# Order of the routing matmuls (rank products and gate logits) within the TensorE turn of the chunk pipeline

A Trainium2 kernel in raw Bass, reviewed for correctness before it was run.

## The reference

~~~python
import numpy as np
import jax
import jax.numpy as jnp
def _softmax(x, axis=-1):
    return jax.nn.softmax(x, axis=axis)
def _gelu(x):
    return jax.nn.gelu(x, approximate=True)
def _silu(x):
    return jax.nn.silu(x)
def _sigmoid(x):
    return jax.nn.sigmoid(x)
def _layernorm(x, axis=-1, eps=1e-05):
    m = jnp.mean(x, axis=axis, keepdims=True)
    v = jnp.var(x, axis=axis, keepdims=True)
    return (x - m) / jnp.sqrt(v + eps)
def _scatter_add(tgt, idx, src, axis=0):
    return tgt.at[idx].add(src)
def _segment_sum(src, seg, n):
    return jax.ops.segment_sum(src, seg, n)
kernel_name = 'mk_adj_ffn_d1_adj_r2_c44228'
def setup_inputs(seed: int=0):
    np.random.seed(seed)
    _w = jnp.asarray
    def _rec_inputs():
        import jax
        import jax.numpy as jnp
        _gk = jax.random.key(seed)
        x = -0.0001546 + 1 * jax.random.normal(jax.random.fold_in(_gk, 1), (128, 128, 128), jnp.float32)
        _a = jax.random.bernoulli(jax.random.fold_in(_gk, 2), 0.125, (128, 128))
        _a = jnp.logical_or(_a, jnp.swapaxes(_a, -1, -2))
        _a = jnp.logical_or(_a, jnp.eye(128, dtype=bool))
        _af = _a.astype(jnp.float32)
        _af = _af * jax.random.uniform(jax.random.fold_in(_gk, 3), (128, 128), jnp.float32, 0.05, 0.999927)
        adj = _af
        return (x, adj)
    x, adj = _rec_inputs()
    def _L0_gnn_setup():
        import jax, jax.numpy as jnp
        import numpy as np
        B, N, D = (2048, 128, 128)
        key = jax.random.key(seed)
        ks = jax.random.split(key, 6)
        return {'label': jax.random.normal(ks[0], (B, N, D), dtype=jnp.float32), 'adj_in': jax.random.uniform(ks[1], (N, N), dtype=jnp.float32), 'adj_out': jax.random.uniform(ks[2], (N, N), dtype=jnp.float32), 'edge_bias': jnp.zeros((N, D), dtype=jnp.float32), 'gate_weight': jax.random.normal(ks[3], (D, 1), dtype=jnp.float32) * (6.0 / (D + 1)) ** 0.5, 'bias_gate': jnp.zeros((N, 1), dtype=jnp.float32), 'out_edge_bias': jnp.zeros((N, D), dtype=jnp.float32), 'out_gate_weight': jax.random.normal(ks[4], (D, 1), dtype=jnp.float32) * (6.0 / (D + 1)) ** 0.5, 'out_bias_gate': jnp.zeros((N, 1), dtype=jnp.float32), 'loop_gate': jax.random.normal(ks[5], (D, 1), dtype=jnp.float32) * (6.0 / (D + 1)) ** 0.5}
    _L0_gnn_all = _L0_gnn_setup()
    _L0_gnn_in = {k: v for k, v in _L0_gnn_all.items() if k in ('edge_bias', 'gate_weight', 'bias_gate', 'out_edge_bias', 'out_gate_weight', 'out_bias_gate', 'loop_gate')}
    del _L0_gnn_all
    def _L0_ffn_setup():
        import jax, jax.numpy as jnp
        import numpy as np
        TOP_K = 2
        key = jax.random.key(seed)
        ks = jax.random.split(key, 4)
        B, L, D, H, E = (8, 2048, 128, 512, 8)
        s = 0.02
        return {'x': jax.random.normal(ks[0], (B, L, D), jnp.float32), 'Wg': jax.random.normal(ks[1], (D, E), jnp.float32) * s, 'bg': jnp.zeros((E,), jnp.float32), 'W1': jax.random.normal(ks[2], (E, D, H), jnp.float32) * s, 'b1': jnp.zeros((E, H), jnp.float32), 'W2': jax.random.normal(ks[3], (E, H, D), jnp.float32) * s, 'b2': jnp.zeros((E, D), jnp.float32)}
    _L0_ffn_all = _L0_ffn_setup()
    _L0_ffn_in = {k: v for k, v in _L0_ffn_all.items() if k in ('Wg', 'bg', 'W1', 'b1', 'W2', 'b2')}
    del _L0_ffn_all
    return {'x': x, 'adj': adj, 'L0_gnn_edge_bias': _L0_gnn_in['edge_bias'], 'L0_gnn_gate_weight': _L0_gnn_in['gate_weight'], 'L0_gnn_bias_gate': _L0_gnn_in['bias_gate'], 'L0_gnn_out_edge_bias': _L0_gnn_in['out_edge_bias'], 'L0_gnn_out_gate_weight': _L0_gnn_in['out_gate_weight'], 'L0_gnn_out_bias_gate': _L0_gnn_in['out_bias_gate'], 'L0_gnn_loop_gate': _L0_gnn_in['loop_gate'], 'L0_ffn_Wg': _L0_ffn_in['Wg'], 'L0_ffn_bg': _L0_ffn_in['bg'], 'L0_ffn_W1': _L0_ffn_in['W1'], 'L0_ffn_b1': _L0_ffn_in['b1'], 'L0_ffn_W2': _L0_ffn_in['W2'], 'L0_ffn_b2': _L0_ffn_in['b2']}
def reference(x, adj, L0_gnn_edge_bias, L0_gnn_gate_weight, L0_gnn_bias_gate, L0_gnn_out_edge_bias, L0_gnn_out_gate_weight, L0_gnn_out_bias_gate, L0_gnn_loop_gate, L0_ffn_Wg, L0_ffn_bg, L0_ffn_W1, L0_ffn_b1, L0_ffn_W2, L0_ffn_b2):
    import jax
    import jax.numpy as jnp
    def _L0_gnn_ref(label, adj_in, adj_out, edge_bias, gate_weight, bias_gate, out_edge_bias, out_gate_weight, out_bias_gate, loop_gate):
        import jax, jax.numpy as jnp
        import numpy as np
        B, N, D = (2048, 128, 128)
        h = label
        origin = jax.lax.stop_gradient(jnp.where(adj_in <= 0, adj_in, 1.0))
        h_in = jnp.einsum('mn,bnd->bmd', origin * adj_in, h)
        in_gate = jnp.einsum('bnd,do->bno', h, gate_weight) + bias_gate
        msg_in = (h_in + edge_bias) * jax.nn.sigmoid(in_gate)
        h_out = jnp.einsum('mn,bnd->bmd', origin.T * adj_out, h)
        out_gate = jnp.einsum('bnd,do->bno', h, out_gate_weight) + out_bias_gate
        msg_out = (h_out + out_edge_bias) * jax.nn.sigmoid(out_gate)
        lp_gate = jnp.einsum('bnd,do->bno', h, loop_gate)
        msg_loop = h * jax.nn.sigmoid(lp_gate)
        return jax.nn.relu(msg_in + msg_out + msg_loop)
    def _L0_ffn_ref(x, Wg, bg, W1, b1, W2, b2):
        import jax, jax.numpy as jnp
        import numpy as np
        TOP_K = 2
        B, L, D = x.shape
        E = W1.shape[0]
        xf = x.reshape(-1, D)
        gate_logits = xf @ Wg + bg
        top_w, top_i = jax.lax.top_k(gate_logits, TOP_K)
        top_w = jax.nn.softmax(top_w, axis=-1)
        w_dense = jnp.sum(jax.nn.one_hot(top_i, E, dtype=xf.dtype) * top_w[..., None], axis=1)
        out = jnp.zeros_like(xf)
        for e in range(E):
            h = jax.nn.gelu(xf @ W1[e] + b1[e], approximate=False)
            out = out + w_dense[:, e:e + 1] * (h @ W2[e] + b2[e])
        return out.reshape(B, L, D)
    x = x + _L0_gnn_ref(_layernorm(x, axis=-1), adj, adj, L0_gnn_edge_bias, L0_gnn_gate_weight, L0_gnn_bias_gate, L0_gnn_out_edge_bias, L0_gnn_out_gate_weight, L0_gnn_out_bias_gate, L0_gnn_loop_gate)
    x = x + _L0_ffn_ref(_layernorm(x, axis=-1), L0_ffn_Wg, L0_ffn_bg, L0_ffn_W1, L0_ffn_b1, L0_ffn_W2, L0_ffn_b2)
    return x
_drawn_inputs = setup_inputs
def setup_inputs(seed=0):
    import zlib
    import numpy as np
    out = dict(_drawn_inputs(seed))
    spreads = {'L0_gnn_edge_bias': (0.0, 0.555),
     'L0_gnn_bias_gate': (0.0, 0.628),
     'L0_gnn_out_edge_bias': (0.0, 0.557),
     'L0_gnn_out_bias_gate': (0.0, 0.628),
     'L0_ffn_bg': (0.0, 0.554),
     'L0_ffn_b1': (0.0, 0.8),
     'L0_ffn_b2': (0.0, 0.351)}
    factors = {'L0_ffn_W1': 4.59, 'L0_ffn_W2': 4.187}
    for name, (base, spread) in spreads.items():
        noise = np.random.default_rng([zlib.crc32(name.encode()), seed]).standard_normal(out[name].shape)
        drawn = base * np.exp(spread * noise) if base else spread * noise
        out[name] = jnp.asarray(drawn.astype(out[name].dtype))
    for name, factor in factors.items():
        out[name] = (out[name] * factor).astype(out[name].dtype)
    return out
~~~

## The kernel before

This version passed the check below.

Parts that the change does not touch are left out, as marked.

~~~python
from contextlib import ExitStack
import concourse.bass as bass
from concourse import mybir
F32 = mybir.dt.float32
F32R = mybir.dt.float32r
BF16 = mybir.dt.bfloat16
I32 = mybir.dt.int32
U32 = mybir.dt.uint32
ALU = mybir.AluOpType
ACT = mybir.ActivationFunctionType
AX_X = mybir.AxisListType.X
P = 128
G = 8
E = 8
EPS = 1e-5
RSQRT_SEED = float(0x5F3759DF)
TILE = 256
BLK = TILE // P
ROW = 2 * P + 4
W_AT, NEXT_AT, TOKEN_AT = 2 * P, 2 * P + 2, 2 * P + 3
PASSES = 2
NREG = PASSES * E
BIG = float(1 << 23)
class Turn:
    def __init__(self, group, step, unroll, total):
        self.group, self.step, self.unroll, self.total = group, step, unroll, total
        self.index = group * unroll + step
    def back(self, n):
        return Turn(self.group, self.step - n, self.unroll, self.total)
    def on(self, n):
# ... lines 31 to 56 left out
def program(nc, x, x_turned, adj, edges, gate_weights, gate_biases, Wg, bg, W1, W2, biases, out):
    N, NB, D = x.shape
    H = W1.shape[2]
    assert N == P and D == P and NB % (4 * G) == 0 and W1.shape[1] == E
    FC = H // P
    CHUNKS = NB // G
    TOKENS = NB * N
    NU = TOKENS // TILE + E - 2
    UNITS = PASSES * NU
    HIGH = (E - 2) * TOKENS
    NROWS = 2 * (E - 1) * TOKENS + 2 * TILE
    UA, UT = 4, 16
    WR, GR, AHEAD = 3, 16, 4
    HB = 2 * H + FC
    EARLY = [2 * AHEAD, 3 * AHEAD]
    IN, BACK = 3, 2
    LATE = 1
    PART = CHUNKS - 4
    FIRST, HEAD = CHUNKS // 2, 16
    HEAD_AT, HEAD_OWN = 2 * PASSES + 1, 2 * PASSES + 2
    POINTS = 8
    RING = 5
    assert CHUNKS % UA == 0 and E == 8 and NU <= P and 16 * NROWS < 1 << 24
    LAG = 6
    TURNS = CHUNKS + LAG
    BLANK = NROWS - 2 * TILE
    ALL = 48 * (UNITS // 48 + 1)
# ... lines 84 to 91 left out
    w_dram = nc.dram_tensor("w_split", (E, 2, P, HB), F32).ap()
    rows = nc.dram_tensor("rows", (NROWS, ROW), F32).ap()
    out_rows = out.rearrange("b n d -> (b n) d")
    with ExitStack() as ctx:
        def sb(name, shape, dt=F32):
            return ctx.enter_context(nc.sbuf_tensor(name, list(shape), dt))
        def sem(name):
            return ctx.enter_context(nc.semaphore(name))
        bank = ctx.enter_context(nc.psum_tensor("bank", [P, 8, 512], F32))
# ... lines 101 to 231 left out
        TABLE_AT, ENDS_AT = 7, (9, 11)
# ... lines 233 to 316 left out
        N_CONST = 19
        block = ctx.enter_context(nc.Block())
        @block.sync
        def _(sp):
            def load_x(t):
                if t.real:
                    wait_turn(sp, s_x1, 1, t.back(4), 1)
                    b = t.index * G
                    sp.dma_start(xs[:, t.slot(4)], x[:, bass.ds(b, G), :]).then_inc(s_x[t.slot(4)], 16)
# ... lines 326 to 383 left out
            MOST = 16 * BLANK + 2 * E - 1
# ... lines 385 to 467 left out
        def _(pool):
# ... lines 469 to 526 left out
            def scatter(t):
                second = t.index >= NU
                if 0 <= t.index - 3 < NU:
                    landed(t.back(3))
                wait_turn(pool, s_done, 1, t, 1)
                g = t.slot(GR)
# ... lines 533 to 543 left out
        def _(act):
# ... lines 545 to 604 left out
            def turn(t):
                norm1(t.back(1), t)
                gates(t.back(1))
                times_in(t.back(2), [1])
                loop_terms(t.back(2), 0)
                norm2(t.back(4), t)
                loop_terms(t.back(2), 1)
                times_in(t.back(1), [0])
                copy_t(t.back(4), s_h2t_ps, s_h2t, h2T, s_logit)
                row_weights(t.back(5))
            act.wait_ge(s_const, N_CONST)
            act.activation(warm[:], start_f[:], ACT.Sigmoid)
# ... lines 617 to 659 left out
        def _(dve):
# ... lines 661 to 746 left out
            def turn(t, before_):
                one, mid, two, rt_, pl = t, t.back(2), t.back(3), t.back(5), t.back(LAG)
                norms = one.real or two.real
                own.sync(before_)
# ... lines 751 to 1029 left out
                first, rows_of, seg, lim, at, start = (unit_at_[:, i] for i in range(6))
                if step == 0:
                    dve.wait_ge(s_totread, 1)
                    own(dve.tensor_scalar(cls_i[:, 1], cls_i[:, 0], TILE.bit_length() - 1, None, ALU.logical_shift_right))
                    own(dve.tensor_copy(dcnt[:, :, 0:1], cnt[:, :, 0:1]))
                    own(dve.tensor_tensor(dcnt[:, :, 1:E], cnt[:, :, 1:E], cnt[:, :, 0:E - 1], ALU.subtract))
                    own(dve.tensor_scalar(node_q[:], node_f[:], -float(HEAD), None, ALU.add))
                if step == 1:
                    own(dve.tensor_copy(base_t, cls_i[:, 1]))
                    own(dve.tensor_scalar(row_of[:, :, 0], node_q[:], float(TILE), None, ALU.mult))
                if step == 2:
                    own(dve.tensor_tensor(tiles, base_t, taken[:], ALU.subtract))
                if step == 3:
                    own(dve.tensor_tensor_scan(upto.rearrange("p k e -> p (k e)"), keep_c[:].rearrange("p k e -> p (k e)"),
                                               tiles.rearrange("p k e -> p (k e)"), 0.0, ALU.mult, ALU.add))
                if step == 4:
                    own(dve.tensor_tensor(base, upto, tiles, ALU.subtract))
                    own(dve.tensor_scalar(last_unit[:], upto[:, :, E - 1], -1.0, None, ALU.add))
                    own(dve.tensor_scalar(blank_units[:], upto[:, 1, E - 1:E], -1.0, float(NU), ALU.mult, ALU.add))
                if step == 5:
                    own(dve.tensor_tensor(base_t, base, taken[:], ALU.subtract))
                    own(dve.tensor_scalar(node_to[:, :, 0], node_q[:], last_unit[:, 0:1], None, ALU.min))
                    own(dve.tensor_scalar(row_of[:, :, 1], node_f[:], blank_units[:], float(TILE), ALU.subtract, ALU.mult))
                    own(dve.tensor_scalar(node_to[:, :, 1], node_f[:], blank_units[:], last_unit[:, 1:2], ALU.subtract, ALU.min))
                if step == 6:
                    own(dve.tensor_scalar(base_row[:], base_t, float(TILE), None, ALU.mult))
                    own(dve.tensor_tensor(node_to[:, :, 1], node_to[:, :, 1], node_least[:], ALU.max))
                    own(dve.tensor_scalar(blank_seg[:], row_of[:, 0:2, 1], 0.0, BIG, ALU.is_lt, ALU.mult))
                    own(dve.tensor_scalar(blank_row[:], row_of[:, 0:2, 1], 0.0, float(BLANK) + 7 / 16, ALU.is_lt, ALU.mult))
                    own(dve.tensor_scalar(is_unit[:], row_of[:, 0, 1:2], 0.0, None, ALU.is_ge))
                if step == 7:
                    own(dve.tensor_copy(base_d[:, :, 0:1], base_row[:, :, 0:1]))
                    own(dve.tensor_tensor(base_d[:, :, 1:E], base_row[:, :, 1:E], base_row[:, :, 0:E - 1], ALU.subtract))
                    for i in range(3):
                        own(dve.tensor_tensor(begun[:, i], base, node_to[:, i].unsqueeze(2).to_broadcast([P, PASSES, E]), ALU.is_le))
                if step == 8:
                    own(dve.tensor_reduce(expert[:], begun[:], AX_X, ALU.add))
                    own(dve.scalar_tensor_tensor(out=from_unit[:], in0=base[:, 0], scalar=float(HEAD), in1=begun[:, 0, 1],
                                                 op0=ALU.add, op1=ALU.mult))
                    for i in range(2):
                        own(dve.tensor_tensor(at_unit[:, 0, i], begun[:, i], base_d[:], ALU.mult))
                        own(dve.tensor_tensor(at_unit[:, 1, i], begun[:, i], dcnt, ALU.mult))
                if step == 9:
                    own(dve.tensor_tensor(change[:], expert[:, 2], held_by[:], ALU.max))
                    own(dve.tensor_reduce(first, at_unit[:, 0], AX_X, ALU.add))
                    own(dve.tensor_reduce(rows_of, at_unit[:, 1], AX_X, ALU.add))
                    own(dve.tensor_reduce(need[:], from_unit[:], AX_X, ALU.max))
                    own(dve.scalar_tensor_tensor(out=start, in0=expert[:, 0:2], scalar=float(TOKENS),
                                                 in1=start_f[:].unsqueeze(1).to_broadcast([P, 2, PASSES]), op0=ALU.mult, op1=ALU.add))
                if step == 10:
                    own(dve.tensor_tensor(change[:], change[:], expert[:, 0], ALU.not_equal))
                    own(dve.tensor_tensor(seg, row_of[:, 0:2], first, ALU.subtract))
                    own(dve.tensor_scalar(lim, rows_of, -float(TILE), 0.0, ALU.add, ALU.max))
                    own(dve.tensor_tensor(start[:, :, 1], start[:, :, 1], blank_row[:], ALU.max))
                if step == 11:
                    own(dve.scalar_tensor_tensor(out=new[:], in0=change[:], scalar=-float(E), in1=expert[:, 0], op0=ALU.mult, op1=ALU.add))
                    own(dve.scalar_tensor_tensor(out=at, in0=seg, scalar=0.0, in1=lim, op0=ALU.max, op1=ALU.min))
                    own(dve.tensor_copy(seg_far[:, 0:1], seg[:, 0, 0:1]))
                    own(dve.tensor_tensor(seg_far[:, 1:2], seg[:, 0, 1:2], blank_seg[:, 0:1], ALU.add))
                if step == 12:
                    own(dve.tensor_tensor(start, start, at, ALU.add))
                    own(dve.tensor_tensor(ends[:, 0], seg_far[:], at[:, 0], ALU.subtract))
                    own(dve.tensor_tensor(ends[:, 1], rows_of[:, 0], at[:, 0], ALU.subtract))
                if step == 13:
                    dve.scalar_tensor_tensor(out=code[:, 0:PASSES], in0=start[:, 1], scalar=16.0, in1=new[:],
                                             op0=ALU.mult, op1=ALU.add).then_inc(s_code, 1)
                    dve.tensor_scalar(code[:, PASSES:2 * PASSES], start[:, 0], 16.0, None, ALU.mult).then_inc(s_code, 1)
                    dve.tensor_scalar(code[:, 2 * PASSES:2 * PASSES + 1], need[:], is_unit[:], 1.0, ALU.mult, ALU.add).then_inc(s_code, 1)
                if step == 14:
                    for k in range(PASSES):
                        dve.tensor_copy(ends_rep[:, :, k], ends[:, :, k].unsqueeze(2).to_broadcast([P, 2, P])).then_inc(s_ends, 1)
            def table_in():
                dve.wait_ge(s_tab_ps, 1)
                dve.tensor_copy(table[:], ps_table).then_inc(s_tab, 1)
            def skips_in(k):
                skips = skip[:].rearrange("p (k t) j -> p j k t", k=PASSES)[:, :, k]
                dve.wait_ge(s_ends_ps, k + 1)
                for j in range(BLK):
                    own(dve.tensor_scalar(skips[:, j], ps_ends[k][:, 1, 0:NU], slot_f[:, j:j + 1], None, ALU.is_le))
                own.sync()
                for j in range(BLK):
                    ins = dve.scalar_tensor_tensor(out=skips[:, j], in0=ps_ends[k][:, 0, 0:NU], scalar=slot_f[:, j:j + 1],
                                                   in1=skips[:, j], op0=ALU.is_gt, op1=ALU.max)
                ins.then_inc(s_endsread, 1)
            def tile_lo(t):
                wait_turn(dve, s_inhi, 1, t, 1)
                k = t.slot(IN)
                dve.tensor_tensor(in_lo[:, k], ps_x(t), in_hi[:, k].bitcast(F32), ALU.subtract).then_inc(s_inlo, 1)
            def hidden_hi(t):
                wait_turn(dve, s_mm2, 1, t, -LATE)
                wait_turn(dve, s_act, 2, t, 2)
                dve.tensor_copy(act_hi[:, t.slot(LATE + 1)], act_f[:, t.slot(2)]).then_inc(s_hhi, 1)
            def hidden_lo(t):
                s = t.slot(LATE + 1)
                wait_turn(dve, s_hhi, 1, t, 1)
                dve.tensor_tensor(act_lo[:, s], act_f[:, t.slot(2)], act_hi[:, s].bitcast(F32), ALU.subtract).then_inc(s_hlo, 1)
            def sum_up(t):
                g, second = t.slot(GR), int(t.index >= NU)
                wait_turn(dve, s_o, 1, t, 1)
                at = TOKEN_AT if second else NEXT_AT
                if t.index == HEAD:
                    dve.wait_ge(s_endsread, PASSES)
                if t.index < HEAD:
                    dve.tensor_copy(to_row[:, g, :], got_i[:, g, :, at])
                else:
                    dve.scalar_tensor_tensor(out=to_row[:, g, :], in0=skip[:, t.index, :], scalar=BIG, in1=got_i[:, g, :, at],
                                             op0=ALU.mult, op1=ALU.max)
                for j in range(BLK):
                    w = got[:, g, j, W_AT + second:W_AT + second + 1]
                    last = dve.scalar_tensor_tensor(out=got[:, g, j, P:2 * P], in0=ps_o(t)[:, j, :], scalar=w,
                                                    in1=got[:, g, j, P:2 * P], op0=ALU.mult, op1=ALU.add)
                last.then_inc(s_done, 1)
            units = range(UNITS)
            for k in units[:IN - 1]:
                tile_lo(unit(k))
            for k in units:
                if k == TABLE_AT + 1:
                    table_in()
                if k - 1 in ENDS_AT:
                    skips_in(ENDS_AT.index(k - 1))
                if k - BACK - 1 in units:
                    sum_up(unit(k - BACK - 1))
                if k + IN - 1 in units:
                    tile_lo(unit(k + IN - 1))
                if k == 1:
                    place_rows(final)
                if 1 <= k <= 7:
                    late_units(2 * k - 2)
                    late_units(2 * k - 1)
                if k == 8:
                    late_units(14)
                if k == UNITS - 1:
                    sum_up(unit(k - BACK))
                hidden_hi(unit(k))
                hidden_lo(unit(k))
            for k in units[-BACK:]:
                sum_up(unit(k))
        @block.tensor
        def _(pe):
            pe.wait_ge(s_const, N_CONST)
            pe.wait_ge(s_adjin, 16)
            pe.transpose(ps_t[:, 0, 0, :], adj_s[:], ident[:]).then_inc(s_adjt, 1)
            def transposed(t, src, s_src, s_dst, bank_free, more):
                for b in range(G):
                    if b % 4 == 0:
                        wait_turn(pe, s_src, 2, t, 1 + b // 4)
                        wait_turn(pe, *bank_free, more + b // 4)
                    last = pe.transpose(ps_t[:, b // 4, b % 4, :], src(b), ident[:])
                    if b % 4 == 3:
                        last.then_inc(s_dst, 1)
            def product(t, k, dst, w, e, s_free, s_dst):
                if t.real:
                    wait_turn(pe, s_h, 2, t, k + 1)
                    if isinstance(t.index, int) and t.index == 0:
                        pe.wait_ge(s_adj, 4)
                    wait_turn(pe, s_free, 2, t, k - 1)
                    pe.matmul(dst[:, k], w[:], hs[:, t.slot(2), 4 * k:4 * k + 4, :], start=True, stop=False)
                    pe.matmul(dst[:, k], ident_r[:], eb_hi[:, e, :].unsqueeze(1).to_broadcast([P, 4, P]), start=False, stop=False)
                    pe.matmul(dst[:, k], ident_r[:], eb_lo[:, e, :].unsqueeze(1).to_broadcast([P, 4, P]), start=False, stop=True).then_inc(s_dst, 1)
            def inner(t, k):
                product(t, k, ps_in, adj_in, 0, s_tin, s_pin)
            def outer(t, k):
                product(t, k, ps_out, adj_out, 1, s_oread, s_prod)
            def ranks(t):
                if t.real:
                    pe.wait_ge(s_gnorm, min(t.index + LAG, CHUNKS))
                    wait_turn(pe, s_slot, 1, t, 0)
                    wait_turn(pe, s_hot, 1, t, 1)
                    pe.matmul(ps_rank, before[:], hot[:, :, 1:G + 1], start=True, stop=False)
                    pe.matmul(ps_rank, ones_b[:], region[:], start=False, stop=False)
                    pe.matmul(ps_rank, ones_b[:], count[:, :, 0:G], start=False, stop=True).then_inc(s_rank, 1)
            def gates(t, k):
                if t.real:
                    if k == 0:
                        if t.index == 0:
                            pe.wait_ge(s_centred, 1)
                        wait_slot(pe, s_xt_in, 16, t, 16)
                        wait_turn(pe, s_gnorm, 1, t, 0)
                        wait_turn(pe, s_rread, 1, t.back(LAG), 1)
                    for b in range(4 * k, 4 * k + 4):
                        last = pe.matmul(ps_gate[:, b, 0:3], x_t[:, t.slot(2), b, :], gate_wc[:], start=True, stop=True)
                    if k == 1:
                        last.then_inc(s_gate, 1)
            def logits(t, k):
                if t.real:
                    wait_turn(pe, s_h2t, 2, t, 1 + k)
                    wait_turn(pe, s_lsum, 1, t, 0)
                    if t.index == 0 and k == 0:
                        pe.wait_ge(s_small, 16 * 3)
                    if t.index == FIRST and k == 0:
                        pe.matmul(ps_part, ones_b[:], count[:, 0:E, G], start=True, stop=True)
                    if t.index == FIRST + 2 and k == 0:
                        pe.wait_ge(s_code_h, 2)
                        pe.transpose(ps_table_h, code[:], ident[:])
                    for b in range(4 * k, 4 * k + 4):
                        last = pe.matmul(ps_logit[:, b, :], h2T[:, b, :], wg_s[:], start=True, stop=True)
                    if k == 1:
                        last.then_inc(s_logit, 1)
            def turn(t):
                inner(t.back(2), 1)
                ranks(t.back(LAG))
                logits(t.back(5), 0)
                outer(t.back(2), 1)
                logits(t.back(5), 1)
                inner(t.back(1), 0)
                gates(t, 0)
                outer(t.back(1), 0)
                gates(t, 1)
                two = t.back(4)
                if two.real:
                    transposed(two, lambda b: row[:, two.index % RING, b, 0:P], s_h2, s_h2t_ps, (s_h2t, 2, two), -1)
            pe.wait_ge(s_gw, 16)
            pe.matmul(ps_mean, mean_m[:], gate_w[:], start=True, stop=True).then_inc(s_mean, 1)
            for k in range(CHUNKS + 2):
                turn(chunk(k))
            def turned_rows(t):
                transposed(t, lambda b: row[:, t.index % RING, b, 0:P], s_h2, s_h2t_ps, (s_h2t, 2, t), -1)
            for k in range(2):
                logits(chunk(CHUNKS - 3), k)
            ranks(chunk(CHUNKS - 4))
            turned_rows(chunk(CHUNKS - 2))
            for k in range(2):
                logits(chunk(CHUNKS - 2), k)
            turned_rows(chunk(CHUNKS - 1))
            ranks(chunk(CHUNKS - 3))
            for k in range(2):
                logits(chunk(CHUNKS - 1), k)
            ranks(chunk(CHUNKS - 2))
            ranks(chunk(CHUNKS - 1))
            pe.wait_ge(s_lsum, CHUNKS)
            pe.matmul(ps_tot.rearrange("p k e -> p (k e)"), ones_b[:], count[:, :, G], start=True, stop=True).then_inc(s_tot, 1)
            def table_turned():
                pe.wait_ge(s_code, 3)
                pe.transpose(ps_table, code[:], ident[:]).then_inc(s_tab_ps, 1)
            def ends_spread(k):
                pe.wait_ge(s_ends, PASSES)
                for i in range(2):
                    last = pe.matmul(ps_ends[k][:, i], ends_rep[:, i, k], ident[:], start=True, stop=True)
                last.then_inc(s_ends_ps, 1)
            def unit_turned(t):
                g = t.slot(GR)
                wait_slot(pe, s_got, 16, t, 16)
                wait_turn(pe, s_done, 1, t, -IN - BACK)
                for j in range(BLK):
                    last = pe.transpose(ps_x(t)[:, j * P:(j + 1) * P], got[:, g, j, 0:P], ident[:])
                last.then_inc(s_xt, 1)
            def layer1(t):
                s, w = t.slot(IN), t.slot(WR)
                wait_slot(pe, s_w1, 16, t, 16)
                wait_turn(pe, s_inlo, 1, t, 1)
                for half in range(2):
                    wait_turn(pe, s_act, 2, t, half - 2)
                    for i in range(2):
                        c = 2 * half + i
                        hi, lo = (w1_slot[w][:, k, c * P:(c + 1) * P] for k in range(2))
                        dst = ps_h(t, half)[:, i, :]
                        pe.matmul(dst, hi, in_hi[:, s], start=True, stop=False)
                        pe.matmul(dst, hi, in_lo[:, s], start=False, stop=False)
                        last = pe.matmul(dst, lo, in_hi[:, s], start=False, stop=True)
                    last.then_inc(s_mm1, 1)
            def layer2(t):
                s, w = t.slot(LATE + 1), t.slot(WR)
                wait_slot(pe, s_w2, 16, t, 16)
                wait_turn(pe, s_hhi, 1, t, 1)
                wait_turn(pe, s_y, 1, t, -1)
                if t.index == TABLE_AT:
                    pe.wait_ge(s_tab, 1)
                if t.index in ENDS_AT:
                    pe.wait_ge(s_endsread, ENDS_AT.index(t.index) + 1)
                for c in range(FC):
                    hi, lo = (w2_slot[w][:, k, c * P:(c + 1) * P] for k in range(2))
                    pe.matmul(ps_y(t), hi, act_hi[:, s, c, :], start=(c == 0), stop=False)
                    pe.matmul(ps_y(t), lo, act_hi[:, s, c, :], start=False, stop=False)
                wait_turn(pe, s_hlo, 1, t, 1)
                for c in range(FC):
                    hi = w2_slot[w][:, 0, c * P:(c + 1) * P]
                    last = pe.matmul(ps_y(t), hi, act_lo[:, s, c, :], start=False, stop=(c == FC - 1))
                last.then_inc(s_mm2, 1)
            def unit_back(t):
                wait_turn(pe, s_y, 1, t, 1)
                if t.index + BACK + 1 < UNITS:
                    wait_turn(pe, s_inlo, 1, t.on(BACK + 1), 1)
                else:
                    wait_turn(pe, s_done, 1, t, -2)
                for j in range(BLK):
                    last = pe.transpose(ps_o(t)[:, j, :], y_t[:, t.slot(BACK), j * P:(j + 1) * P], ident[:])
                last.then_inc(s_o, 1)
            pe.wait_ge(s_rread, CHUNKS)
            pe.wait_ge(s_totread, 1)
            units = range(UNITS)
            for k in units[:IN]:
                unit_turned(unit(k))
            for k in units:
                layer1(unit(k))
                if k - BACK in units:
                    unit_back(unit(k - BACK))
                if k - LATE in units:
                    layer2(unit(k - LATE))
                if k == TABLE_AT:
                    table_turned()
                if k in ENDS_AT:
                    ends_spread(ENDS_AT.index(k))
                if k + IN in units:
                    unit_turned(unit(k + IN))
            for k in units[-BACK:-LATE]:
                unit_back(unit(k))
            for k in units[-LATE:]:
                layer2(unit(k))
            for k in units[-LATE:]:
                unit_back(unit(k))
def laid_out(x, adj, L0_gnn_edge_bias, L0_gnn_gate_weight, L0_gnn_bias_gate, L0_gnn_out_edge_bias, L0_gnn_out_gate_weight,
             L0_gnn_out_bias_gate, L0_gnn_loop_gate, L0_ffn_Wg, L0_ffn_bg, L0_ffn_W1, L0_ffn_b1, L0_ffn_W2, L0_ffn_b2):
    import numpy as np
    x, W1, W2 = (np.asarray(a) for a in (x, L0_ffn_W1, L0_ffn_W2))
    E_, D, H = W1.shape
    biases = np.zeros((E_, 2, P, H // P), x.dtype)
    biases[:, 0] = np.asarray(L0_ffn_b1).reshape(E_, H // P, P).transpose(0, 2, 1)
    biases[:, 1, :, 0] = np.asarray(L0_ffn_b2)
    return {
        "x": x.transpose(1, 0, 2),
        "x_turned": x.transpose(2, 0, 1),
        "adj": adj,
        "edges": np.stack([np.asarray(L0_gnn_edge_bias), np.asarray(L0_gnn_out_edge_bias)], axis=1),
        "gate_weights": np.concatenate([np.asarray(a) for a in (L0_gnn_gate_weight, L0_gnn_out_gate_weight, L0_gnn_loop_gate)], axis=1),
        "gate_biases": np.concatenate([np.asarray(a) for a in (L0_gnn_bias_gate, L0_gnn_out_bias_gate)], axis=1),
        "Wg": L0_ffn_Wg,
        "bg": L0_ffn_bg,
        "W1": W1.transpose(1, 0, 2),
        "W2": W2.reshape(E_, H // P, P, D).transpose(2, 0, 1, 3).reshape(P, E_, H),
        "biases": biases,
    }
def kernel(**inputs):
    import numpy as _np
    import concourse.bacc as _bacc
    from concourse import mybir as _mybir
    from concourse.bass_utils import run_bass_kernel_spmd as _run
    nc = _bacc.Bacc("TRN2", target_bir_lowering=False, num_devices=1)
    arrays, args = {}, []
    for name, a in laid_out(**inputs).items():
        a = _np.ascontiguousarray(a)
        arrays[f"in_{name}_dram"] = a
        args.append(nc.dram_tensor(f"in_{name}_dram", a.shape, _mybir.dt.from_np(a.dtype), kind="ExternalInput").ap())
    shape = inputs["x"].shape
    args.append(nc.dram_tensor("out_0_dram", shape, _mybir.dt.float32, kind="ExternalOutput").ap())
    program(nc, *args)
    r = _run(nc, [arrays], core_ids=[0])
    return r.results[0]["out_0_dram"]
~~~

## The change

The TensorE turn runs several chunks at different stages: the adjacency products, the gate products, the router logits of chunk t-5 and the rank products of chunk t-6. The change issues the first half of the logits before the rank products. The logits need the turned rows that ScalarE copied in the previous turn, while the rank products wait for the whole VectorE routing chain. TensorE can therefore do ready work during that wait.

~~~diff
--- before.py
+++ after.py
@@ -1226,10 +1226,10 @@
                     if k == 1:
                         last.then_inc(s_logit, 1)
             def turn(t):
                 inner(t.back(2), 1)
+                logits(t.back(5), 0)
                 ranks(t.back(LAG))
-                logits(t.back(5), 0)
                 outer(t.back(2), 1)
                 logits(t.back(5), 1)
                 inner(t.back(1), 0)
                 gates(t, 0)
~~~

## The check

The check is the build for the chip, then a run in the instruction-level simulator with its race detector on. The run must end, and the outputs must be finite and agree with the reference within bounds. The ways it can end:

A. it passes
B. a data race: two accesses to the same memory (SBUF, PSUM or DRAM) that nothing orders, a PSUM bank conflict among them
C. a semaphore race: a wait that different increments can meet, or an increment or clear that is not ordered with a wait and can change what the wait sees
D. deadlock or hang: instructions wait on each other for ever, whether the build finds the cycle, the simulator stops, or the run times out
E. NaN or inf turns up in an output or on the way
F. wrong values: finite, but they differ from the reference by more than the check allows
G. a read of memory that was never written or still holds another tile's data, or an access out of bounds
H. the build refuses the kernel: no space, an operand or instruction that the hardware rules do not allow, or a check of the builder such as low-precision accumulation
I. the chip stops the program with an error

## The review, before the run

The diff adds no instruction, operand or increment. What changes is which waits TensorE has already passed when it issues `logits(t.back(5), 0)`. Previously that call ran behind the waits of `ranks(t.back(LAG))` in the same turn: `s_gnorm` >= t, `s_slot` >= t-6 and `s_hot` >= t-5. Now it has only its own: `s_h2t` >= 2(t-5)+1 and `s_lsum` >= t-5.

**Signals from TensorE: safe.** `s_rank` rides on the last rank matmul and `s_logit` on the last matmul of k == 1. `logits(..., 1)` still follows `ranks`, so `s_logit` of chunk t-5 still implies that the rank matmuls of t-6 have finished reading `hot`, `region` and `count`. Totals per chunk are unchanged.

**Accumulation groups: safe.** The three `ps_rank` matmuls stay consecutive. Each logit matmul has `start=True, stop=True`. No start flag lands inside an open group, so the bit-clearing rule on the Trainium skill's PSUM page is not met.

**PSUM banks: appear safe.** The bank map is left out, but the waits show the sharing. `gates` waits on `s_gnorm` and `s_rread`, and `ranks` waits on `s_gnorm`, so gate and rank results seem to share a bank. `logits` waits on `s_lsum` alone, which points to another bank. At t = 5 logits already ran with no real `ranks` before them, so they did not depend on the `s_gnorm` wait.

**Deadlock in ordinary turns: unlikely.** `s_h2t` for chunk t-5 comes from ScalarE turn t-1, after transposes issued in TensorE turn t-1. `s_lsum` >= t-5 comes from VectorE turn t-1. Neither needs `ranks(t-6)`. The epilogue already issues both halves of `logits(chunk(CHUNKS - 3), k)` before `ranks(chunk(CHUNKS - 4))`.

**Deadlock at FIRST+2: open.** In turn FIRST+7, `pe.wait_ge(s_code_h, 2)` now precedes `ranks(FIRST+1)`. If VectorE finished the head codes only after its turn-FIRST+7 wait for that rank, there would be a cycle. The two-chunk gap after `ps_part` suggests that the codes are finished earlier, but those lines are not shown.

**The place that deserves the least trust** is the one-off inside k == 0: `pe.matmul(ps_part, ones_b[:], count[:, 0:E, G], start=True, stop=True)` at `t.index == FIRST`. Here logits is not just reading `h2T`; it reads the running expert counts that VectorE updates every chunk.

- The turn is FIRST+5. The old order ran `ranks(FIRST-1)` first, with `wait_turn(pe, s_hot, 1, t, 1)`, so `s_hot` >= FIRST. That is the wait that `ranks` relies on before it reads `count[:, :, 0:G]` of the same chunk.
- The new order has met only `s_hot` >= FIRST-1, from `ranks(FIRST-2)` in the previous turn. The update for chunk FIRST-1 is one short of covered.
- `s_lsum` >= FIRST is the remaining candidate. By its use it releases `ps_logit` for the next chunk, so it most likely fires when VectorE reads the logits and adds the bias. The top-two choice, the one-hot and the count scan come after that.
- The final total follows the same pattern: `ps_tot` reads `count[:, :, G]` after `ranks(chunk(CHUNKS - 1))` has waited for `s_hot` >= CHUNKS, with `s_lsum` as a separate wait.
- `s_h2t`, `s_oread` and `s_gnorm` concern other stages. None visibly covers the count scan of FIRST-1, though the VectorE order within a turn is left out.

The write of `count[..., G]` for chunk FIRST-1 and TensorE's read of it for `ps_part` therefore look unordered in SBUF. The later overwrite by chunk FIRST can still be held by `s_logit`. Timing may usually deliver the right value, but a race detector looks for an ordering edge. If `s_lsum` is in fact raised after the scan, the version passes.

**Numerics, shapes and build:** same operands and same sums, so nothing new. A stale partial count could misplace the head tiles, but the race would be reported first.

Chances: A 28, B 56, C 2, D 9, E 0.5, F 2.5, G 1, H 0.5, I 0.5.

Forecast: B.

## The result

The version failed with a data race.

~~~text
RaceCondition: Single-core race (core 0)
READ(count) without proper synchronization with prior op WRITE(count) which is DVE instruction #619, but this READ is only synchronized with DVE instructions through #582.
Prior Instruction I-11206 : DVE TensorScalarPtr wait:S[dve_own]>=190 out=[dt.bfloat16@count_set:[[144, 128], [1, 144]]] in=[dt.float32@keep_set:[[144, 128], [1, 144]], 0, dt.bfloat16@hot_set:[[144, 128], [1, 144]]] op0=AluOpType.mult reverse0=False op1=AluOpType.add reverse1=False apply_transpose=False is_tensor_scalar_addr=False is_scalar_tensor_tensor=True is_tensor_tensor_scan=True negate_second_output=False  update:S[counts_of_chunk_ready]++1
Current Instruction I-14152 :  PE Matmult wait:S[logits_read]>=8 out=[dt.float32@bank_set+3600:[[4096, 128], [1, 8]]] in=[dt.bfloat16@count_set+8:[[144, 128], [9, 8]], dt.bfloat16@ones_b_set:[[128, 128], [1, 128]]] start_tensor_calc=True stop_tensor_calc=True tile_size=(128, 128) tile_position=(0, 0) 
~~~

## The repair

A later version passed the same check. Against the failing version:

~~~diff
--- before.py
+++ after.py
@@ -1211,18 +1211,19 @@
                     if k == 1:
                         last.then_inc(s_gate, 1)
             def logits(t, k):
                 if t.real:
                     wait_turn(pe, s_h2t, 2, t, 1 + k)
                     wait_turn(pe, s_lsum, 1, t, 0)
                     if t.index == 0 and k == 0:
                         pe.wait_ge(s_small, 16 * 3)
                     if t.index == FIRST and k == 0:
+                        pe.wait_ge(s_hot, FIRST)
                         pe.matmul(ps_part, ones_b[:], count[:, 0:E, G], start=True, stop=True)
                     if t.index == FIRST + 2 and k == 0:
                         pe.wait_ge(s_code_h, 2)
                         pe.transpose(ps_table_h, code[:], ident[:])
                     for b in range(4 * k, 4 * k + 4):
                         last = pe.matmul(ps_logit[:, b, :], h2T[:, b, :], wg_s[:], start=True, stop=True)
                     if k == 1:
                         last.then_inc(s_logit, 1)
             def turn(t):
~~~

## Why

**The lines at fault.** In `turn`, the change puts `logits(t.back(5), 0)` ahead of `ranks(t.back(LAG))`. Inside `logits` sits a one-off instruction that is not about logits: at `t.index == FIRST` and `k == 0`, `pe.matmul(ps_part, ones_b[:], count[:, 0:E, G], start=True, stop=True)`. It reads the running counts that VectorE writes.

**Which trip.** `laid_out` gives `x` as `(1, 0, 2)`, so `NB` is 128, `CHUNKS` is 128 / 8 = 16 and `FIRST` is 8. The read is issued in TensorE turn 13, where `t.back(5)` is chunk 8 and `t.back(LAG)` is chunk 7. The tool's reader fits. Its wait is `S[logits_read]>=8`, which is `wait_turn(pe, s_lsum, 1, t, 0)` for chunk 8. Its operand `count_set+8` with `[9, 8]` is column `G` of eight rows of nine.

**Before the change.** In turn 13, `ranks` of chunk 7 came first and waited with `wait_turn(pe, s_hot, 1, t, 1)`, which is `s_hot` >= 8. The partial-count matmul followed it on the same engine and inherited that order. It had no wait of its own for `count`.

**After the change.** The last `s_hot` wait that TensorE has passed is that of `ranks` for chunk 6 in turn 12, which is `s_hot` >= 7. The eighth increment, for chunk 7, is not covered.

The prior instruction in the message is the scan that writes all 144 elements per partition of `count` and raises `counts_of_chunk_ready`. The reader is ordered only through VectorE instruction #582, while that scan is #619. So `s_lsum` >= 8 does not reach the scan, nor does any other wait TensorE had passed. The scan and the matmul are unordered over the same bytes of SBUF.

**The repair.** `pe.wait_ge(s_hot, FIRST)` stands directly before the matmul. It asks for eight increments, the bound that `ranks` of chunk 7 used to supply. The increment is attached to the scan itself, so the read now follows the completed write. That is a cure and does not merely silence the detector.

The new order in `turn` stays, and the run passed with it. Moving `logits` forward is therefore harmless for the ordinary logit matmuls. The early `pe.wait_ge(s_code_h, 2)` in turn 15, now ahead of `ranks` of chunk 9, forms no cycle either.

In turn 13 the repair takes back part of what the move gained, since TensorE again waits for `s_hot` >= 8 before that first half. In the other turns it adds no wait.

**Not settled.** The lines that create the semaphores are left out. That `counts_of_chunk_ready` is `s_hot` is inferred from the update on the scan and from the passing repair; that `logits_read` is `s_lsum` is inferred from the name and the bound of 8. Which of TensorE's waits reaches #582 is not shown, nor what value the unordered read would have returned.

## On a chip

The hazard is real on a chip: the Trainium skill's "Trainium Architecture — The Big Picture" says that engines run in parallel, synchronise only through semaphores, and that unsynced access to the same memory is a hazard. TensorE could read the counts without chunk 7, or half updated, and `ps_part` would then not hold the counts through chunk 7. How often the timing would allow it, and what a wrong partial count does to the head tiles, is shown nowhere above.

## The review in hindsight

The review was right in both letter and cause. The deciding step was to look inside `logits` for instructions that run only once, and then to compare the `s_hot` bound before and after the move: "The new order has met only `s_hot` >= FIRST-1". From that it named the exact pair, the count update of chunk FIRST-1 and the read for `ps_part`.

It left open whether `s_lsum` is raised after the scan and judged that it most likely is not. The message confirms this, since the read is ordered only through #582 and the scan is #619. The lines that would have settled it beforehand are left out, so the remaining doubt was fair.

Its other open point, a cycle through `pe.wait_ge(s_code_h, 2)`, is closed by the repair run, which passed with the same order of calls.

## What to carry to other kernels

When calls on one engine are swapped, list every wait the moved call used to inherit from the call it now precedes, and check each operand it reads or writes against the waits that remain. Look inside the moved helper for one-off branches such as `t.index == FIRST`, since they may read data that the helper's ordinary work never touches. A read that depends on another engine's write should, unless a wait that its engine has already passed covers that write, carry its own wait, for example on the semaphore raised by that write, with the count worked out for that trip.
